# A change to a kernel

A Trainium2 kernel in raw Bass. Each change is traced through the code before it is run; then its result is given, and at the end why.

## The kernel

This version passes the check below. Parts that the changes do not touch are left out, as marked.

~~~python
from contextlib import ExitStack
import numpy as np
import concourse.bass as bass
from concourse import mybir
F32 = mybir.dt.float32
BF16 = mybir.dt.bfloat16
I32 = mybir.dt.int32
ACT = mybir.ActivationFunctionType
ALU = mybir.AluOpType
AX = mybir.AxisListType
NB, T, D, H = 8, 512, 128, 16
DH = D // H
HB = 3
TT = T // 128
G, J = 4, 4
QUADS = G * TT
EPS = 1e-5
PARTS = 3
HALF = DH // 2
PROD = 6 * DH
SH = 96
KROWS = SH + PARTS
BIG = -3.0e38
LA, LB = 0, 1
JOBS = 2 * NB
OROW = 32
SUMROW = DH
# ... lines 28 to 35 left out
class Turn:
    def __init__(self, layer, t, t0):
        self.layer, self.t, self.t0 = layer, t, t0
        self.job, self.job0 = layer * NB + t, layer * NB + t0
        self.front_a = layer == LA and t0 + 2 < NB
        self.tail = self.job0 > 0
        self.front_b = 2 <= self.job0 < NB + 2
        self.b_a = t + 2
        self.b_b = self.job - 2
        prev = self.job - 1
        self.tail_layer = LA if self.job0 <= NB else LB
        self.tail_b = prev - self.tail_layer * NB
# ... lines 48 to 58 left out
    def number(self, name):
        base = PROLOGUE_STEPS
        for job in range(self.job0):
            base += len(Turn(job // NB, job % NB, job % NB).order)
        return base + self.order[name] + len(self.order) * (self.t - self.t0)
    def group_after(self, g, ahead):
        if g + ahead < G:
            return self.layer, self.t, g + ahead
        if self.job0 == JOBS - 1:
            return None
        if self.layer == LA and self.t0 == NB - 1:
            return LB, 0, g + ahead - G
        return self.layer, self.t + 1, g + ahead - G
class LastTail:
    job, tail_layer, tail_b = JOBS, LB, NB - 1
    def number(self, name):
        last = Turn(LB, NB - 1, NB - 1)
        return last.number(last_name(last)) + 1 + TAIL_ORDER.index(name)
def last_name(turn):
    return max(turn.order, key=turn.order.get)
PROLOGUE = ["norm_A0", "qk_even_A0", "qk_odd_A0", "v_A0",
            "norm_A1", "qk_even_A1", "qk_odd_A1", "v_A1", "shift_first"]
# ... lines 81 to 87 stand in the diff
def turns(eng, body):
    for layer, (lo, hi) in ((LA, LOOP_A), (LB, LOOP_B)):
        for t in range(lo):
            body(Turn(layer, t, t))
        with eng.Fori(lo, hi) as t:
            body(Turn(layer, t, lo))
        for t in range(hi, NB):
            body(Turn(layer, t, t))
# ... lines 96 to 102 stand in the diff
            return ctx.enter_context(nc.sbuf_tensor(name, shape, dt))
        def pb(name, shape):
            return ctx.enter_context(nc.psum_tensor(name, shape, F32))
        def sem(name):
            return ctx.enter_context(nc.semaphore(name))
        parts_dram = [nc.dram_tensor(f"parts_{n}", (NB, 2, PARTS, 2, HALF * H, T), BF16).ap() for n in "ab"]
        recip_dram = nc.dram_tensor("recip", (H, T), F32).ap()
        x_all = sb("x_all", [128, NB, TT, D])
        v_all = sb("v_all", [128, NB, TT, D])
        qr = sb("qr", [128, G, J, T], BF16)
# ... lines 113 to 121 stand in the diff
        recips = sb("recips", [128, T // 8])
        recip_cols = sb("recip_cols", [128, T])
        attn_t = sb("attn_t", [128, T])
# ... lines 125 to 141 left out
        wqkv = {"A": sb("wqkv_a", [128, 3, D]), "B": sb("wqkv_b", [128, 3, D])}
# ... lines 143 to 145 left out
        bout = sb("bout", [128, D])
        w_int = [sb(f"w_int{n}", [128, HB * 128], I32) for n in range(3)]
        wg = sb("wg", [128, HB * 128])
# ... lines 149 to 157 stand in the diff
        wait_here = sb("wait_here", [128, 2])
        ps_t = [pb(f"ps_t{n}", [128, T]) for n in range(2)]
# ... lines 160 to 165 stand in the diff
        k_filled = sem("k_filled")
        vaug_filled = sem("vaug_filled")
        half_filled = sem("half_filled")
        cast = sem("cast")
        step_written = sem("step_written")
# ... lines 171 to 183 stand in the diff
        recip_done = sem("recip_done")
        recip_stored, recip_loaded = sem("recip_stored"), sem("recip_loaded")
        attn_scaled = sem("attn_scaled")
        ln_stats = {k: sem(f"ln_stats_{k}") for k in kinds}
        ln_aggr = {k: sem(f"ln_aggr_{k}") for k in kinds}
        ln_eps = {k: sem(f"ln_eps_{k}") for k in kinds}
        ln_rstd = {k: sem(f"ln_rstd_{k}") for k in kinds}
        ln_done = {k: sem(f"ln_done_{k}") for k in kinds}
        bias_added = sem("bias_added")
        high_done = {k: sem(f"high_done_{k}") for k in "AB"}
        mid_done = {k: sem(f"mid_done_{k}") for k in "AB"}
        rest_done = sem("rest_done_B")
        low_done = {k: sem(f"low_done_{k}") for k in "AB"}
        rope_mul, rope_done = sem("rope_mul"), sem("rope_done")
# ... lines 198 to 204 stand in the diff
            return (qt + 1) * 128 if layer == LB else T
        block = ctx.enter_context(nc.Block())
        @block.sync
        def _(sp):
            x_v = x.rearrange("b (i p) d -> p b i d", p=128)
            out_v = out.rearrange("b (i p) d -> p b i d", p=128)
            sp.dma_start(x_all[:, 0, :, :], x_v[:, 0, :, :]).then_inc(x_first, 16)
            sp.dma_start(identf[:, :], ident).then_inc(loaded["ident"], 16)
            sp.dma_start(wqkv["A"][:, :, :], w_qkv_a).then_inc(loaded["qkv_a"], 16)
            sp.dma_start(bqk[:, :], b_qk_a).then_inc(loaded["qkv_a"], 16)
            sp.dma_start(bv[:, :], b_v_a.partition_broadcast(128)).then_inc(loaded["qkv_a"], 16)
# ... lines 216 to 228 stand in the diff
                for side in range(2):
                    sp.dma_start(parts_dram[layer][b, side].rearrange("s e p t -> p (s e) t"),
                                 qk_parts[kind][64 * side:64 * side + 64, :, :, :]
                                 .rearrange("p s e t -> p (s e) t")).then_inc(parts_stored[layer], 16)
            def load_rows(group, number):
                layer, b, g = group
                if not_met(QUADS * (number - G + 1)):
                    sp.wait_ge(st_ready, QUADS * (number - G + 1))
                if g == 0:
                    sp.wait_ge(parts_stored[layer], 16 * PARTS_DMAS * (b + 1))
# ... lines 239 to 242 left out
                for part, count in ((0, 3), (1, 2), (2, 1)):
                    rows = count * DH
                    sp.dma_start(qr[row:row + rows, g, :, :], q[0:rows, heads, :]).then_inc(rows_loaded[g], 16)
                    k_part = k[DH * part:DH * part + DH, heads, :].unsqueeze(0)
                    sp.dma_start(kr[row:row + rows, g, :, :],
# ... lines 248 to 257 stand in the diff
                    if not_met(job):
                        sp.wait_ge(attn_scaled, job)
                for j in range(J):
# ... lines 261 to 268 stand in the diff
                sp.wait_ge(recip_stored, 16 * (job + 1))
                src = recip_dram.unsqueeze(1).broadcast_to([H, DH, T])
                sp.dma_start(recip_cols[:, :], src).then_inc(recip_loaded, 16)
            def store_out(b, down):
                sp.wait_ge(step_read, down + 1)
                sp.dma_start(out_v[:, b, :, :], x_all[:, b, :, :]).then_inc(out_stored, 16)
            def body(turn):
                first = G * turn.job
                for g in range(G):
                    group = turn.group_after(g, 3)
                    if group:
# ... lines 280 to 290 stand in the diff
                        store_parts(LB, turn.b_b)
                if turn.tail and turn.tail_layer == LB:
                    store_out(turn.tail_b, turn.number("down"))
            store_parts(LA, 0)
            for g in range(3):
                if g == 0:
# ... lines 297 to 304 stand in the diff
            store_out(NB - 1, LastTail().number("down"))
            sp.wait_ge(out_stored, 16 * NB)
        @block.tensor
        def _(pe):
            def step_bank(number):
                if not_met(number):
                    pe.wait_ge(step_read, number)
            def transpose_norm(kind, count, number):
                step_bank(number)
                pe.wait_ge(ln_done[kind], count)
                for i in range(TT):
                    mm = nc.tensor.transpose(ps_step[:, 128 * i:128 * i + 128], normed[kind][:, i, :], identf[:, :])
                mm.then_inc(step_written, 1)
            def project_qk(kind, e, number):
                step_bank(number)
                nc.tensor.matmul(ps_step[:, :], wqkv[kind][:, e, :], normed_t[kind][:, :],
                                 start=True, stop=True).then_inc(step_written, 1)
            def project_v(kind, number):
                step_bank(number)
                for i in range(TT):
                    mm = nc.tensor.matmul(ps_step[:, 128 * i:128 * i + 128],
# ... lines 326 to 336 stand in the diff
                for i in range(TT):
                    mm = nc.tensor.matmul(ps_step[:, 128 * i:128 * i + 128], attn_t[:, 128 * i:128 * i + 128],
                                          wout[turn.tail_layer][:, :], start=True, stop=True)
                mm.then_inc(step_written, 1)
            def project_hidden(w, hb, number):
                step_bank(number)
                nc.tensor.matmul(ps_step[:, :], w[:, 128 * hb:128 * hb + 128], normed_t["mid"][:, :],
                                 start=True, stop=True).then_inc(step_written, 1)
            def down_proj(number):
                step_bank(number)
                for i in range(TT):
                    for hb in range(HB):
                        mm = nc.tensor.matmul(ps_step[:, 128 * i:128 * i + 128],
# ... lines 350 to 352 left out
            def step(turn, u, half):
# ... lines 354 to 379 left out
                elif name.startswith("gate"):
                    project_hidden(wg, int(name[-1]), number)
                elif name.startswith("up"):
# ... lines 383 to 389 stand in the diff
                    pe.wait_ge(rows_loaded[g], 16 * ROWS_DMAS * (job + 1))
                if not_met(number - 1):
                    pe.wait_ge(max_done, number - 1)
                bank = ps_s[pair]
                keys = last_key(layer, qt)
                for n in range(2):
                    j = 2 * pair + n
# ... lines 397 to 403 stand in the diff
                if not_met(number - 1):
# ... lines 405 to 422 stand in the diff
                                          probs[:, kb % 2, j, q0:T], start=kb == 0, stop=kb == TT - 1)
                mm.then_inc(pv_done, 1)
            def body(turn):
                for u in range(QUADS):
                    g, kb = divmod(u, TT)
# ... lines 428 to 434 stand in the diff
                    if group:
                        scores(group[0], group[2], kb, 0, ahead, turn.job + (g >= 2))
# ... lines 437 to 441 left out
                    step(turn, u, 1)
                    if turn.job0 or u:
# ... lines 444 to 450 stand in the diff
            project_qk("A", 1, 2)
            project_v("A", 3)
            for qt in range(TT):
# ... lines 454 to 461 left out
                else:
                    project_v("A", 7)
            for qt in range(TT):
# ... lines 465 to 471 stand in the diff
            weigh_values(LB, G - 1, TT - 1, QUADS * JOBS - 1, G * JOBS - 1)
            last = LastTail()
# ... lines 474 to 484 left out
        def _(act):
# ... lines 486 to 488 left out
            def high_part_a(e, b, number):
# ... lines 490 to 492 left out
                nc.scalar.activation(qk_parts["A"][:, 0, e, :], ps_step[:, :], ACT.Identity,
                                     bias=bqk[:, e:e + 1]).then_inc(high_done["A"], 1)
            def mid_part(kind, b, odd=None):
                if kind == "A":
                    act.wait_ge(step_read, odd + 1)
                else:
                    act.wait_ge(rest_done, b + 1)
                nc.scalar.copy(qk_parts[kind][:, 1, :, :], qk_rest[kind][:, :, :]).then_inc(mid_done[kind], 1)
            def raw_b(e, b, number):
                act.wait_ge(step_written, number + 1)
                act.wait_ge(rope_mul, 2 * b)
                nc.scalar.copy(qk_raw[:, e, :], ps_step[:, :]).then_inc(step_read, 1)
            def high_part_b(b):
# ... lines 506 to 519 stand in the diff
            def copy_o(g, job):
                act.wait_ge(pv_done, TT * (G * job + g + 1))
                if not_met(16 * O_DMAS * (2 * job + g // 2)):
                    act.wait_ge(o_moved[g % 2], 16 * O_DMAS * (2 * job + g // 2))
                nc.scalar.copy(o_raw[:, g % 2, :], ps_o[:, :]).then_inc(o_copied, 1)
            def exp(layer, kb, j, quad):
                unit = J * quad + j
                q0 = first_query(layer, kb)
                act.wait_ge(st_ready, unit + 1)
# ... lines 529 to 531 left out
                nc.scalar.activation(probs[:, kb % 2, j, q0:T], ps_t[j % 2][:, q0:T], ACT.Exp,
                                     scale=1.0 if layer == LA else float(DH) ** -0.5).then_inc(exp_done, 1)
            def step(turn, u, half):
                name = turn.steps.get((u, half))
                if name is not None:
# ... lines 537 to 549 left out
                    elif name == "qk_odd_B":
                        raw_b(1, turn.b_b, number)
# ... lines 552 to 558 stand in the diff
                    quad = QUADS * turn.job + u
                    exp(turn.layer, kb, 0, quad)
                    exp(turn.layer, kb, 1, quad)
                    if kb == 1 and (turn.job0 or g):
                        copy_o((g - 1) % G, turn.job - (g == 0))
# ... lines 564 to 571 stand in the diff
                        high_part_b(turn.b_b)
                    if u == HIGH_B_QUAD + 2 and turn.front_b:
                        mid_part("B", turn.b_b)
                    step(turn, u, 1)
            act.wait_ge(loaded["qkv_a"], 48)
            for b in range(2):
                copy_norm("A", 4 * b)
# ... lines 579 to 586 stand in the diff
            copy_norm("mid", last.number("norm_mid"))
            for hb in range(HB):
                tanh(JOBS - 1, hb, last.number(f"gate{hb}"))
# ... lines 590 to 601 stand in the diff
                dve.wait_ge(ln_aggr[kind], count)
                nc.vector.tensor_scalar_add(var_eps[kind][:, :], meanvar[kind][:, :, 1], EPS).then_inc(ln_eps[kind], 1)
            def rest_part_a(e, b):
                dve.wait_ge(high_done["A"], 2 * b + e + 1)
                if not_met(b):
                    dve.wait_ge(low_done["A"], b)
                nc.vector.scalar_tensor_tensor(out=qk_rest["A"][:, e, :], in0=ps_step[:, :], scalar=bqk[:, e:e + 1],
                                               in1=qk_parts["A"][:, 0, e, :], op0=ALU.add,
                                               op1=ALU.subtract).then_inc(step_read, 1)
            def copy_v(layer, b, number):
                dve.wait_ge(step_written, number + 1)
                dst = v_all[:, b, :, :]
                src = ps_step[:, :].rearrange("p (i d) -> p i d", i=TT)
                if layer == LA:
                    op = nc.vector.tensor_tensor(dst, src, bv[:, :].unsqueeze(1).broadcast_to([128, TT, D]), ALU.add)
                else:
# ... lines 618 to 635 stand in the diff
                dve.wait_ge(tanh_done, count)
                nc.vector.scalar_tensor_tensor(out=gate_act[:, :], in0=tanh_g[:, :], scalar=1.0, in1=ps_step[:, :],
                                               op0=ALU.add, op1=ALU.mult).then_inc(step_read, 1)
            def up(hb, number):
                dve.wait_ge(step_written, number + 1)
                nc.vector.tensor_tensor(hidden[:, hb, :], ps_step[:, :], gate_act[:, :], ALU.mult).then_inc(step_read, 1)
            def reciprocals(job):
                for half in range(2):
                    dve.wait_ge(o_moved[half], 16 * O_DMAS * (G // 2) * (job + 1))
                nc.vector.reciprocal(recips[:, :], sums[:, :]).then_inc(recip_done, 1)
# ... lines 646 to 652 stand in the diff
                if name is not None:
                    number = turn.number(name)
# ... lines 655 to 665 left out
                    elif name == "down":
                        residual(turn.tail_b, number)
                    elif name.startswith("gate"):
# ... lines 669 to 676 stand in the diff
                    group = turn.group_after(g, 2)
                    pairs = 2 * (QUADS * turn.job + u + 2 * TT)
# ... lines 679 to 683 left out
                    if u == 0 and turn.front_b:
                        norm_stats("B", turn.b_b, turn.b_b + 1)
                    if u == RECIP_QUAD[turn.layer] and turn.tail:
# ... lines 687 to 709 stand in the diff
                        maxima(LA, g, qt, pair, 2 * TT * g + 2 * qt + pair)
                    if g == 0:
                        if qt == 1:
                            rest_part_a(0, 1)
                        elif qt == 2:
# ... lines 715 to 724 stand in the diff
            residual(NB - 1, last.number("out_proj"))
            norm_stats("mid", NB - 1, JOBS)
            for hb in range(HB):
                gate(JOBS - 1, hb)
                up(hb, last.number(f"up{hb}"))
# ... lines 730 to 746 stand in the diff
                                        ALU.add).then_inc(bias_added, 1)
            def copy_values(group, number):
                layer, b, g = group
                if not_met(TT * (number - G + 1)):
                    pool.wait_ge(pv_done, TT * (number - G + 1))
                src = v_all[:, b, :, J * DH * g:J * DH * (g + 1)].rearrange("p i (j d) -> p i j d", j=J)
                nc.gpsimd.tensor_copy(vaug[:, g, :, :, 0:DH], src).then_inc(vaug_copied, 1)
            def low_part(kind, b):
# ... lines 755 to 767 stand in the diff
                nc.gpsimd.tensor_tensor(qk_rot[:, 1, :], by_sin[:, 0, :], by_cos[:, 1, :],
                                        ALU.add).then_inc(rope_done, 1)
            def rest_part_b(b):
                pool.wait_ge(high_done["B"], b + 1)
                nc.gpsimd.tensor_tensor(qk_rest["B"][:, :, :], qk_rot[:, :, :], qk_parts["B"][:, 0, :, :],
                                        ALU.subtract).then_inc(rest_done, 1)
# ... lines 774 to 808 stand in the diff
            nc.gpsimd.memset(kr[SH:128, :, :, :], 1.0).then_inc(k_filled, 1)
            pool.wait_ge(k_filled, 2)
# ... lines 811 to 814 left out
            nc.gpsimd.memset(vaug[:, :, :, :, SUMROW:SUMROW + 1], 1.0).then_inc(vaug_filled, 1)
            pool.wait_ge(vaug_filled, 2)
            pool.wait_ge(step_read, 4)
# ... lines 818 to 821 left out
            pool.wait_ge(step_read, 8)
            pool.wait_ge(loaded["rest"], 16 * REST_DMAS)
            add_bias(0)
            add_bias(1)
            turns(pool, body)
# ... lines 827 to 833 stand in the diff
    q, k = _by_pairs(wq), _by_pairs(wk)
    return np.ascontiguousarray(np.stack([np.concatenate([q[:, 0], k[:, 0]], 1),
# ... lines 836 to 842 left out
def kernel(L0_attn_a_x, L0_attn_a_w1, L0_attn_a_b1, L0_attn_a_w2, L0_attn_a_b2, L0_attn_b_wq, L0_attn_b_wk,
# ... lines 844 to 848 left out
    wd = np.asarray(L0_ffn_w_down)
    cos, sin = _rope_tables()
    later = np.arange(128)[None, :] > np.arange(128)[:, None]
    mask_s = np.where(later, np.float32(BIG), np.float32(0.0))
    arrays = dict(
# ... lines 854 to 860 left out
        w_out_b=np.asarray(L0_attn_b_wo).T,
        w_gate=np.asarray(L0_ffn_w_gate).T,
# ... lines 863 to 869 stand in the diff
        a = np.ascontiguousarray(arrays[name])
        ins[f"in_{name}"] = a
# ... lines 872 to 876 left out
~~~

## The check

Each version is built for the chip and then run in the instruction-level simulator with its race detector on. The run must end, and the outputs must be finite and agree with the reference within bounds. A version can fail by a data race, a semaphore race, a deadlock, NaN or inf, wrong values, a read of memory that it has not written, or a refusal by the build. The simulator fills memory that was never written with NaN and refuses most reads of bytes that still belong to an earlier tile.

## Change 1, to the kernel above

~~~diff
--- before.py
+++ after.py
@@ -81,7 +81,7 @@
 PROLOGUE_STEPS = len(PROLOGUE)
 RECIP_QUAD = {LA: 2, LB: 3}
 HIGH_B_QUAD = 9
-REST_DMAS = 11
+REST_DMAS = 10
 CASTS = 5
 LOOP_A = (2, 6)
 LOOP_B = (2, 7)
@@ -96,7 +96,7 @@
 def not_met(count):
     return not isinstance(count, int) or count > 0
 def hybrid_block_kernel(nc, x, w_qkv_a, b_qk_a, b_v_a, w_out_a, b_out_a, w_qkv_b, w_out_b,
-                        w_gate, w_up, w_down, ident, mask_s, mask_t, rope_cos, rope_sin, out):
+                        w_gate, w_up, w_down, ident, mask_s, rope_cos, rope_sin, out):
     ctx = ExitStack()
     with ctx:
         def sb(name, shape, dt=F32):
@@ -113,9 +113,11 @@
         kr = sb("kr", [128, G, J, T], BF16)
         vaug = sb("vaug", [128, G, TT, J, OROW])
         probs = sb("probs", [128, 2, J, T])
-        negmax = sb("negmax", [128, 2, J, TT])
-        shift_rest = sb("shift_rest", [16, 128])
-        shift_parts = sb("shift_parts", [16, PARTS, 128], BF16)
+        negmax = sb("negmax", [128, J, TT])
+        negmax_rest = sb("negmax_rest", [128, J, TT])
+        negmax_cols = sb("negmax_cols", [128, 128], BF16)
+        negmax_parts = negmax_cols[:, 0:PARTS * J * TT].rearrange("p (s j q) -> p s j q", s=PARTS, j=J)
+        shift_rows = sb("shift_rows", [PARTS * J * TT, 128], BF16)
         o_raw = sb("o_raw", [128, 2, T])
         o_cols = sb("o_cols", [128, T])
         sums = sb("sums", [128, T // 8])
@@ -149,9 +151,9 @@
         wu = sb("wu", [128, HB * 128])
         wd = sb("wd", [128, HB * 128])
         identf = sb("identf", [128, 128])
-        masks_f = sb("masks_f", [128, 2, 128])
+        mask_f = sb("mask_f", [128, 128])
         identb = sb("identb", [128, 128], BF16)
-        masks_b = sb("masks_b", [128, 2, 128], BF16)
+        mask_b = sb("mask_b", [128, 128], BF16)
         cosines = sb("cosines", [128, T])
         sines = sb("sines", [128, T])
         minus_half = sb("minus_half", [128, TT])
@@ -160,6 +162,7 @@
         ps_s = [pb(f"ps_s{n}", [128, 2, T]) for n in range(2)]
         ps_o = pb("ps_o", [128, T])
         ps_step = pb("ps_step", [128, T])
+        ps_step_b = ps_step[:, :].bitcast(BF16)
         x_first, x_others = sem("x_first"), sem("x_others")
         loaded = {n: sem(f"loaded_{n}") for n in ("ident", "qkv_a", "rest")}
         q_zeroed = sem("q_zeroed")
@@ -171,13 +174,13 @@
         step_read = sem("step_read")
         st_ready = sem("st_ready")
         exp_done = sem("exp_done")
+        masked = sem("masked")
         pv_done = sem("pv_done")
         s_ready = sem("s_ready")
         max_done = sem("max_done")
         rows_loaded = [sem(f"rows_loaded{g}") for g in range(G)]
         vaug_copied = sem("vaug_copied")
-        shift_high, shift_mid = sem("shift_high"), sem("shift_mid")
-        shift_low = sem("shift_low")
+        shift_split = sem("shift_split")
         shift_loaded = sem("shift_loaded")
         o_copied = sem("o_copied")
         o_moved = [sem(f"o_moved{n}") for n in range(2)]
@@ -198,7 +201,7 @@
         parts_stored = [sem("parts_stored_a"), sem("parts_stored_b")]
         tanh_done = sem("tanh_done")
         out_stored = sem("out_stored")
-        ROWS_DMAS, SHIFT_DMAS, O_DMAS, PARTS_DMAS = 6, PARTS, 2 * J, 2
+        ROWS_DMAS, O_DMAS, PARTS_DMAS = 6, J + 1, 2
         def first_query(layer, kb):
             return kb * 128 if layer == LB else 0
         def last_key(layer, qt):
@@ -216,13 +219,11 @@
             rest = [(bout[:, :], b_out_a.partition_broadcast(128)), (wout[LA][:, :], w_out_a),
                     (wqkv["B"][:, :, :], w_qkv_b), (wout[LB][:, :], w_out_b),
                     (w_int[0][:, :], w_gate), (w_int[1][:, :], w_up), (w_int[2][:, :], w_down),
-                    (masks_f[:, 0, :], mask_s), (masks_f[:, 1, :], mask_t),
+                    (mask_f[:, :], mask_s),
                     (cosines[:, :], rope_cos), (sines[:, :], rope_sin)]
             assert len(rest) == REST_DMAS
-            for b in range(1, NB):
-                sp.dma_start(x_all[:, b, :, :], x_v[:, b, :, :]).then_inc(x_others, 16)
-            for dst, src in rest:
-                sp.dma_start(dst, src).then_inc(loaded["rest"], 16)
+            sp.dma_start(x_all[:, 1:NB, :, :].rearrange("p b i d -> p (b i) d"),
+                         x_v[:, 1:NB, :, :].rearrange("p b i d -> p (b i) d")).then_inc(x_others, 16)
             def store_parts(layer, b):
                 kind = "AB"[layer]
                 sp.wait_ge(low_done[kind], b + 1)
@@ -248,10 +249,8 @@
                                  k_part.broadcast_to([count, DH, J, T])).then_inc(rows_loaded[g], 16)
                     row += rows
             def load_shift(g, number):
-                sp.wait_ge(shift_low, number + 1)
-                for part in range(PARTS):
-                    sp.dma_start(qr[SH + part:SH + part + 1, g, :, :],
-                                 shift_parts[:, part, :]).then_inc(shift_loaded, 16)
+                sp.wait_ge(step_read, number + 1)
+                sp.dma_start(qr[SH:KROWS, g, :, :], shift_rows[:, :]).then_inc(shift_loaded, 16)
             def move_o(g, number, job):
                 sp.wait_ge(o_copied, number + 1)
                 if g == 0:
@@ -261,8 +260,8 @@
                     h = J * g + j
                     src = o_raw[OROW * j:OROW * j + DH, g % 2, :]
                     sp.dma_start(o_cols[DH * h:DH * h + DH, :], src).then_inc(o_moved[g % 2], 16)
-                    src = o_raw[OROW * j + SUMROW:OROW * j + SUMROW + 1, g % 2, :]
-                    sp.dma_start(sums[8 * h:8 * h + 8, :], src).then_inc(o_moved[g % 2], 16)
+                src = o_raw[SUMROW:128:OROW, g % 2, :]
+                sp.dma_start(sums[8 * J * g:8 * J * (g + 1), :], src).then_inc(o_moved[g % 2], 16)
             def spread_recips(job):
                 sp.wait_ge(recip_done, job + 1)
                 sp.dma_start(recip_dram.rearrange("h (c t) -> (h c) t", c=8), recips[:, :]).then_inc(recip_stored, 16)
@@ -280,11 +279,11 @@
                         load_rows(group, first + g + 3)
                     if turn.job0 or g:
                         move_o((g - 1) % G, first + g - 1, turn.job - (g == 0))
+                    group = turn.group_after(g, 1)
+                    if group:
+                        load_shift(group[2], turn.number(f"shift{g}"))
                     if g == 0 and turn.tail:
                         spread_recips(turn.job - 1)
-                    group = turn.group_after(g, 1)
-                    if group:
-                        load_shift(group[2], first + g + 1)
                     if g == 1 and turn.front_a:
                         store_parts(LA, turn.b_a)
                     if g == 3 and turn.front_b:
@@ -297,8 +296,10 @@
                     sp.wait_ge(q_zeroed, 1)
                     sp.wait_ge(k_filled, 2)
                 load_rows((LA, 0, g), g)
+            for dst, src in rest:
+                sp.dma_start(dst, src).then_inc(loaded["rest"], 16)
             store_parts(LA, 1)
-            load_shift(0, 0)
+            load_shift(0, 8)
             turns(sp, body)
             move_o(G - 1, G * JOBS - 1, JOBS - 1)
             spread_recips(JOBS - 1)
@@ -326,11 +327,10 @@
                                           normed_t[kind][:, 128 * i:128 * i + 128], wqkv[kind][:, 2, :],
                                           start=True, stop=True)
                 mm.then_inc(step_written, 1)
-            def transpose_max(parity, number_of_group, number):
+            def transpose_max(number_of_group, number):
                 step_bank(number)
-                pe.wait_ge(max_done, 2 * TT * (number_of_group + 1))
-                src = negmax[:, parity, :, :].rearrange("p j q -> p (j q)")
-                nc.tensor.transpose(ps_step[0:16, 0:128], src, identf[:, :]).then_inc(step_written, 1)
+                pe.wait_ge(shift_split, 4 * (number_of_group + 1))
+                nc.tensor.transpose(ps_step_b[:, 0:128], negmax_cols[:, :], identb[:, :]).then_inc(step_written, 1)
             def out_proj(turn, number):
                 step_bank(number)
                 pe.wait_ge(attn_scaled, turn.job)
@@ -383,7 +383,7 @@
                     project_hidden(wu, int(name[-1]), number)
                 elif name.startswith("shift"):
                     g = int(name[-1])
-                    transpose_max((g + 1) % 2, G * turn.job + g + 1, number)
+                    transpose_max(G * turn.job + g + 1, number)
             def scores(layer, g, qt, pair, number_of_group, job):
                 number = 2 * TT * number_of_group + 2 * qt + pair
                 if qt == 0 and pair == 0:
@@ -397,7 +397,7 @@
                     mm = nc.tensor.matmul(bank[:, n, 0:keys], qr[0:SH, g, j, 128 * qt:128 * qt + 128],
                                           kr[0:SH, g, j, 0:keys], start=True, stop=layer == LA)
                     if layer == LB:
-                        mm = nc.tensor.matmul(bank[:, n, keys - 128:keys], identb[:, :], masks_b[:, 0, :],
+                        mm = nc.tensor.matmul(bank[:, n, keys - 128:keys], identb[:, :], mask_b[:, :],
                                               start=False, stop=True)
                 mm.then_inc(s_ready, 1)
             def scores_t(layer, g, kb, j, number):
@@ -405,18 +405,17 @@
                     pe.wait_ge(exp_done, number - 1)
                 q0 = first_query(layer, kb)
                 bank = ps_t[j % 2]
-                mm = nc.tensor.matmul(bank[:, q0:T], kr[0:KROWS, g, j, 128 * kb:128 * kb + 128],
-                                      qr[0:KROWS, g, j, q0:T], start=True, stop=layer == LA)
-                if layer == LB:
-                    mm = nc.tensor.matmul(bank[:, q0:q0 + 128], identb[:, :], masks_b[:, 1, :],
-                                          start=False, stop=True)
-                mm.then_inc(st_ready, 1)
+                nc.tensor.matmul(bank[:, q0:T], kr[0:KROWS, g, j, 128 * kb:128 * kb + 128],
+                                 qr[0:KROWS, g, j, q0:T], start=True, stop=True).then_inc(st_ready, 1)
             def weigh_values(layer, g, kb, quad, number_of_group):
                 if kb == 0:
                     if not_met(number_of_group):
                         pe.wait_ge(o_copied, number_of_group)
                     pe.wait_ge(vaug_copied, number_of_group + 1)
-                pe.wait_ge(exp_done, J * (quad + 1))
+                if layer == LA:
+                    pe.wait_ge(exp_done, J * (quad + 1))
+                else:
+                    pe.wait_ge(masked, quad - QUADS * NB + 1)
                 q0 = first_query(layer, kb)
                 for j in range(J):
                     mm = nc.tensor.matmul(ps_o[OROW * j:OROW * j + OROW, q0:T], vaug[:, g, kb, j, :],
@@ -428,7 +427,7 @@
                     quad = QUADS * turn.job + u
                     group = turn.group_after(g, 2)
                     if kb == 0:
-                        pe.wait_ge(shift_loaded, 16 * SHIFT_DMAS * (G * turn.job + g + 1))
+                        pe.wait_ge(shift_loaded, 16 * (G * turn.job + g + 1))
                     ahead = G * turn.job + g + 2
                     scores_t(turn.layer, g, kb, 0, J * quad)
                     scores_t(turn.layer, g, kb, 1, J * quad + 1)
@@ -444,7 +443,7 @@
                         before = (u - 1) % QUADS
                         weigh_values(turn.layer if u else turn.tail_layer, before // TT, before % TT,
                                      quad - 1, G * turn.job + g - (kb == 0))
-            pe.wait_ge(loaded["ident"], 16)
+            pe.wait_ge(cast, 1)
             transpose_norm("A", 1, 0)
             pe.wait_ge(loaded["qkv_a"], 48)
             project_qk("A", 0, 1)
@@ -465,7 +464,7 @@
                 for pair in range(2):
                     scores(LA, 1, qt, pair, 1, 0)
                 if qt == 0:
-                    transpose_max(0, 0, 8)
+                    transpose_max(0, 8)
             pe.wait_ge(cast, CASTS)
             pe.wait_ge(loaded["rest"], 16 * REST_DMAS)
             turns(pe, body)
@@ -506,14 +505,10 @@
                 act.wait_ge(rope_done, 2 * (b + 1))
                 act.wait_ge(parts_stored[LB], 16 * PARTS_DMAS * b)
                 nc.scalar.copy(qk_parts["B"][:, 0, :, :], qk_rot[:, :, :]).then_inc(high_done["B"], 1)
-            def shift_high_part(number_of_group, number):
+            def copy_shift(number_of_group, number):
                 act.wait_ge(step_written, number + 1)
-                if not_met(16 * SHIFT_DMAS * number_of_group):
-                    act.wait_ge(shift_loaded, 16 * SHIFT_DMAS * number_of_group)
-                nc.scalar.copy(shift_parts[:, 0, :], ps_step[0:16, 0:128]).then_inc(shift_high, 1)
-            def shift_mid_part(number):
-                act.wait_ge(step_read, number + 1)
-                nc.scalar.copy(shift_parts[:, 1, :], shift_rest[:, :]).then_inc(shift_mid, 1)
+                act.wait_ge(shift_loaded, 16 * number_of_group)
+                nc.scalar.copy(shift_rows[:, :], ps_step_b[0:PARTS * J * TT, 0:128]).then_inc(step_read, 1)
             def tanh(job, hb, number):
                 act.wait_ge(step_written, number + 1)
                 nc.scalar.activation(tanh_g[:, :], ps_step[:, :], ACT.Tanh, scale=0.5).then_inc(tanh_done, 1)
@@ -552,7 +547,7 @@
                     elif name.startswith("gate"):
                         tanh(turn.job - 1, int(name[-1]), number)
                     elif name.startswith("shift"):
-                        shift_high_part(G * turn.job + int(name[-1]) + 1, number)
+                        copy_shift(G * turn.job + int(name[-1]) + 1, number)
             def body(turn):
                 for u in range(QUADS):
                     g, kb = divmod(u, TT)
@@ -564,8 +559,6 @@
                     step(turn, u, 0)
                     exp(turn.layer, kb, 2, quad)
                     exp(turn.layer, kb, 3, quad)
-                    if kb == 1 and turn.group_after(g, 1):
-                        shift_mid_part(turn.number(f"shift{g}"))
                     if u == 3 and turn.front_a:
                         mid_part("A", turn.b_a, turn.number("qk_odd_A"))
                     if u == HIGH_B_QUAD and turn.front_b:
@@ -579,8 +572,7 @@
                 high_part_a(0, b, 4 * b + 1)
                 high_part_a(1, b, 4 * b + 2)
                 mid_part("A", b, 4 * b + 2)
-            shift_high_part(0, 8)
-            shift_mid_part(8)
+            copy_shift(0, 8)
             turns(act, body)
             copy_o(G - 1, JOBS - 1)
             last = LastTail()
@@ -590,12 +582,11 @@
         @block.vector
         def _(dve):
             def norm_stats(kind, b, count):
-                nc.vector.memset(wait_here[:, 0:1], 0.0)
                 for i in range(TT):
                     op = nc.vector.bn_stats(stats[kind][:, i, :], x_all[:, b, i, :])
                 op.then_inc(ln_stats[kind], 1)
                 dve.wait_ge(ln_stats[kind], count)
-                nc.vector.memset(wait_here[:, 1:2], 0.0)
+                nc.vector.memset(wait_here[:, 0:1], 0.0)
                 for i in range(TT):
                     op = nc.vector.bn_aggr(meanvar[kind][:, i, :], stats[kind][:, i, :])
                 op.then_inc(ln_aggr[kind], 1)
@@ -618,18 +609,22 @@
                     dve.wait_ge(vaug_copied, G * (b + 1))
                     op = nc.vector.tensor_copy(dst, src)
                 op.then_inc(step_read, 1)
-            def shift_rest_part(number_of_group):
-                dve.wait_ge(shift_high, number_of_group + 1)
-                nc.vector.tensor_tensor(shift_rest[:, :], ps_step[0:16, 0:128], shift_parts[:, 0, :],
-                                        ALU.subtract).then_inc(step_read, 1)
-            def shift_low_part(number_of_group):
-                dve.wait_ge(shift_mid, number_of_group + 1)
-                nc.vector.tensor_tensor(shift_parts[:, 2, :], shift_rest[:, :], shift_parts[:, 1, :],
-                                        ALU.subtract).then_inc(shift_low, 1)
+            def split_maxima(number_of_group):
+                before = 4 * number_of_group
+                high, mid, low = (negmax_parts[:, n, :, :] for n in range(PARTS))
+                dve.wait_ge(max_done, 2 * TT * (number_of_group + 1))
+                nc.vector.tensor_copy(high, negmax[:, :, :]).then_inc(shift_split, 1)
+                dve.wait_ge(shift_split, before + 1)
+                nc.vector.tensor_tensor(negmax_rest[:, :, :], negmax[:, :, :], high, ALU.subtract).then_inc(shift_split, 1)
+                dve.wait_ge(shift_split, before + 2)
+                nc.vector.tensor_copy(mid, negmax_rest[:, :, :]).then_inc(shift_split, 1)
+                dve.wait_ge(shift_split, before + 3)
+                nc.vector.tensor_tensor(low, negmax_rest[:, :, :], mid, ALU.subtract).then_inc(shift_split, 1)
             def residual(b, number):
                 dve.wait_ge(step_written, number + 1)
                 nc.vector.tensor_tensor(x_all[:, b, :, :], ps_step[:, :].rearrange("p (i d) -> p i d", i=TT),
                                         x_all[:, b, :, :], ALU.add).then_inc(step_read, 1)
+                dve.wait_ge(x_first, 16)
                 dve.wait_ge(step_read, number + 1)
             def gate(job, hb):
                 count = HB * job + hb + 1
@@ -646,7 +641,7 @@
             def maxima(layer, g, qt, pair, number):
                 keys = last_key(layer, qt)
                 dve.wait_ge(s_ready, number + 1)
-                nc.vector.tensor_reduce(negmax[:, g % 2, 2 * pair:2 * pair + 2, qt], ps_s[pair][:, :, 0:keys],
+                nc.vector.tensor_reduce(negmax[:, 2 * pair:2 * pair + 2, qt], ps_s[pair][:, :, 0:keys],
                                         AX.X, ALU.max, negate=True).then_inc(max_done, 1)
             def step(turn, u, half):
                 name = turn.steps.get((u, half))
@@ -669,8 +664,6 @@
                         gate(turn.job - 1, int(name[-1]))
                     elif name.startswith("up"):
                         up(int(name[-1]), number)
-                    elif name.startswith("shift"):
-                        shift_rest_part(G * turn.job + int(name[-1]) + 1)
             def body(turn):
                 for u in range(QUADS):
                     g, kb = divmod(u, TT)
@@ -687,23 +680,21 @@
                         reciprocals(turn.job - 1)
                     if group:
                         maxima(group[0], group[2], kb, 1, pairs + 1)
-                    if kb == 1 and turn.group_after(g, 1):
-                        shift_low_part(G * turn.job + g + 1)
+                        if kb == TT - 1:
+                            split_maxima(G * turn.job + g + 2)
                     step(turn, u, 1)
-            nc.vector.memset(qr[:, :, :, :].rearrange("p g j t -> p (g j t)").bitcast(F32), 0.0).then_inc(q_zeroed, 1)
             dve.wait_ge(x_first, 16)
             norm_stats("A", 0, 1)
+            nc.vector.memset(negmax_cols[:, :].bitcast(F32), 0.0)
+            dve.wait_ge(loaded["ident"], 16)
+            nc.vector.tensor_copy(identb[:, :], identf[:, :]).then_inc(cast, 1)
+            nc.vector.memset(qr[:, :, :, :].rearrange("p g j t -> p (g j t)").bitcast(F32), 0.0).then_inc(q_zeroed, 1)
             dve.wait_ge(loaded["qkv_a"], 48)
             rest_part_a(0, 0)
             rest_part_a(1, 0)
             copy_v(LA, 0, 3)
-            dve.wait_ge(x_others, 16 * (NB - 1))
+            dve.wait_ge(x_others, 16)
             norm_stats("A", 1, 2)
-            dve.wait_ge(loaded["rest"], 16 * REST_DMAS)
-            for dst, src, scale in ((wg, w_int[0], 1.0 / 127.0), (wu, w_int[1], 1.0 / 127.0), (wd, w_int[2], 0.5 / 127.0)):
-                nc.vector.tensor_scalar(dst[:, :], src[:, :], scale, None, ALU.mult).then_inc(cast, 1)
-            nc.vector.tensor_copy(identb[:, :], identf[:, :]).then_inc(cast, 1)
-            nc.vector.tensor_copy(masks_b[:, :, :], masks_f[:, :, :]).then_inc(cast, 1)
             for g in range(2):
                 for qt in range(TT):
                     for pair in range(2):
@@ -715,10 +706,11 @@
                             rest_part_a(1, 1)
                         elif qt == 3:
                             copy_v(LA, 1, 7)
-                    elif qt == 0:
-                        shift_rest_part(0)
-                    elif qt == 1:
-                        shift_low_part(0)
+                split_maxima(g)
+            dve.wait_ge(loaded["rest"], 16 * REST_DMAS)
+            for dst, src, scale in ((wg, w_int[0], 1.0 / 127.0), (wu, w_int[1], 1.0 / 127.0), (wd, w_int[2], 0.5 / 127.0)):
+                nc.vector.tensor_scalar(dst[:, :], src[:, :], scale, None, ALU.mult).then_inc(cast, 1)
+            nc.vector.tensor_copy(mask_b[:, :], mask_f[:, :]).then_inc(cast, 1)
             turns(dve, body)
             reciprocals(JOBS - 1)
             last = LastTail()
@@ -730,17 +722,21 @@
             residual(NB - 1, last.number("down"))
         @block.gpsimd
         def _(pool):
-            def norm(kind, b, count):
+            def norm_1(kind, b, count):
                 pool.wait_ge(ln_eps[kind], count)
                 nc.gpsimd.tensor_tensor(rstd[kind][:, :, 0], var_eps[kind][:, :], minus_half[:, :],
                                         ALU.pow).then_inc(ln_rstd[kind], 1)
                 mean = meanvar[kind][:, :, 0:1].broadcast_to([128, TT, D])
                 nc.gpsimd.tensor_tensor(centred[kind][:, :, :], x_all[:, b, :, :], mean,
                                         ALU.subtract).then_inc(ln_rstd[kind], 1)
+            def norm_2(kind, count):
                 pool.wait_ge(ln_rstd[kind], 2 * count)
                 nc.gpsimd.tensor_tensor(normed[kind][:, :, :], centred[kind][:, :, :],
                                         rstd[kind][:, :, :].broadcast_to([128, TT, D]),
                                         ALU.mult).then_inc(ln_done[kind], 1)
+            def norm(kind, b, count):
+                norm_1(kind, b, count)
+                norm_2(kind, count)
             def add_bias(b):
                 nc.gpsimd.tensor_tensor(x_all[:, b, :, :], x_all[:, b, :, :],
                                         bout[:, :].unsqueeze(1).broadcast_to([128, TT, D]),
@@ -755,13 +751,14 @@
                 pool.wait_ge(mid_done[kind], b + 1)
                 nc.gpsimd.tensor_tensor(qk_parts[kind][:, 2, :, :], qk_rest[kind][:, :, :], qk_parts[kind][:, 1, :, :],
                                         ALU.subtract).then_inc(low_done[kind], 1)
-            def rope(b, odd):
+            def rope_1(b, odd):
                 pool.wait_ge(step_read, odd + 1)
                 both = [128, 2, T]
                 nc.gpsimd.tensor_tensor(by_cos[:, :, :], qk_raw[:, :, :], cosines[:, :].unsqueeze(1).broadcast_to(both),
                                         ALU.mult).then_inc(rope_mul, 1)
                 nc.gpsimd.tensor_tensor(by_sin[:, :, :], qk_raw[:, :, :], sines[:, :].unsqueeze(1).broadcast_to(both),
                                         ALU.mult).then_inc(rope_mul, 1)
+            def rope_2(b):
                 pool.wait_ge(rope_mul, 2 * (b + 1))
                 nc.gpsimd.tensor_tensor(qk_rot[:, 0, :], by_cos[:, 0, :], by_sin[:, 1, :],
                                         ALU.subtract).then_inc(rope_done, 1)
@@ -774,35 +771,50 @@
             def scale_attn(job):
                 pool.wait_ge(recip_loaded, 16 * (job + 1))
                 nc.gpsimd.tensor_tensor(attn_t[:, :], o_cols[:, :], recip_cols[:, :], ALU.mult).then_inc(attn_scaled, 1)
+            def mask(kb, quad):
+                pool.wait_ge(exp_done, J * (quad + 1))
+                nc.gpsimd.tensor_tensor(wait_here[:, 1:2], minus_half[:, 0:1], minus_half[:, 1:2], ALU.mult)
+                diagonal = probs[:, kb % 2, :, 128 * kb:128 * kb + 128]
+                nc.gpsimd.affine_select(out=diagonal, in_=diagonal, compare_op=ALU.is_ge, fill=0.0, base=0,
+                                        pattern=[[0, J], [1, 128]], channel_multiplier=-1).then_inc(masked, 1)
             def body(turn):
                 first = G * turn.job
+                late = turn.layer == LB
                 if turn.front_a:
-                    norm("A", turn.b_a, turn.b_a + 1)
+                    norm_1("A", turn.b_a, turn.b_a + 1)
+                    norm_2("A", turn.b_a + 1)
                     add_bias(turn.b_a)
-                for g in range(G):
+                for u in range(QUADS):
+                    g, kb = divmod(u, TT)
                     group = turn.group_after(g, 3)
-                    if group:
+                    if kb == 1 and group:
                         copy_values(group, first + g + 3)
-                    if g == 0:
-                        if turn.front_b:
-                            norm("B", turn.b_b, turn.b_b + 1)
-                        if turn.tail:
-                            scale_attn(turn.job - 1)
-                        if turn.front_a:
-                            low_part("A", turn.b_a)
-                            pool.wait_ge(step_read, turn.number("v_A") + 1)
-                    elif g == 1:
-                        if turn.tail and turn.layer == LA:
-                            norm("mid", turn.tail_b, turn.job)
-                        if turn.front_b:
-                            rope(turn.b_b, turn.number("qk_odd_B"))
-                        if turn.tail and turn.layer == LB:
-                            norm("mid", turn.tail_b, turn.job)
-                    elif g == 2:
-                        if turn.front_b:
+                    if turn.front_b:
+                        if u == 1:
+                            norm_1("B", turn.b_b, turn.b_b + 1)
+                        elif u == 2:
+                            norm_2("B", turn.b_b + 1)
+                        elif u == 6:
+                            rope_1(turn.b_b, turn.number("qk_odd_B"))
+                        elif u == 7:
+                            rope_2(turn.b_b)
+                        elif u == 10:
                             rest_part_b(turn.b_b)
+                        elif u == 12:
                             low_part("B", turn.b_b)
                             pool.wait_ge(step_read, turn.number("v_B") + 1)
+                    if turn.tail:
+                        if u == (5 if late else 3):
+                            scale_attn(turn.job - 1)
+                        elif u == (8 if late else 5):
+                            norm_1("mid", turn.tail_b, turn.job)
+                        elif u == (9 if late else 6):
+                            norm_2("mid", turn.job)
+                    if u == 4 and turn.front_a:
+                        low_part("A", turn.b_a)
+                        pool.wait_ge(step_read, turn.number("v_A") + 1)
+                    if turn.layer == LB:
+                        mask(kb, QUADS * turn.job + u)
             nc.gpsimd.memset(minus_half[:, :], -0.5).then_inc(half_filled, 1)
             nc.gpsimd.memset(kr[:, :, :, :].rearrange("p g j t -> p (g j t)").bitcast(F32), 0.0).then_inc(k_filled, 1)
             pool.wait_ge(k_filled, 1)
@@ -827,7 +839,7 @@
             scale_attn(JOBS - 1)
             norm("mid", NB - 1, JOBS)
 _NAMES = ["x", "w_qkv_a", "b_qk_a", "b_v_a", "w_out_a", "b_out_a", "w_qkv_b", "w_out_b",
-          "w_gate", "w_up", "w_down", "ident", "mask_s", "mask_t", "rope_cos", "rope_sin"]
+          "w_gate", "w_up", "w_down", "ident", "mask_s", "rope_cos", "rope_sin"]
 def _by_pairs(w):
     return w.reshape(w.shape[0], H, HALF, 2).transpose(0, 3, 2, 1).reshape(w.shape[0], 2, HALF * H)
 def _qkv(wq, wk, wv):
@@ -863,7 +875,7 @@
         w_up=np.asarray(L0_ffn_w_up).T,
         w_down=wd.T.reshape(HB, 128, D).transpose(1, 0, 2).reshape(128, HB * D),
         ident=np.eye(128, dtype=np.float32),
-        mask_s=mask_s, mask_t=mask_s.T, rope_cos=cos, rope_sin=sin)
+        mask_s=mask_s, rope_cos=cos, rope_sin=sin)
     nc = _bacc.Bacc("TRN2", target_bir_lowering=False, num_devices=1)
     ins, args = {}, []
     for name in _NAMES:
~~~

### Trace

1. The hunks, in order.
- `REST_DMAS` 11→10, `mask_t` dropped, mask buffers become `mask_f`, `mask_b`.
- `negmax` loses its parity axis. New: `negmax_rest`, `negmax_cols` [128,128] BF16, `shift_rows` [48,128] BF16, `ps_step_b`.
- `masked` and `shift_split` are new semaphores; `shift_high`, `shift_mid`, `shift_low` go. `O_DMAS` 2*J→J+1.
- SP: one merged `x_others` DMA, the rest DMAs moved behind the first three `load_rows`, one shift DMA, one sums DMA, `load_shift` ahead of `spread_recips`.
- PE: bf16 `transpose_max`, no mask matmul in `scores_t`, `weigh_values` waits on `masked` in layer B.
- ACT: `copy_shift` replaces two functions. DVE: `split_maxima`, moved casts and memsets.
- Pool: `mask`, norm and rope split in halves, body walks 16 quads.

2. Constants. DH=8, TT=4, T=512, SUMROW=8, KROWS=99. The rest list holds bout, two wout, wqkv B, three w_int, one mask, cosines and sines: 10. Casts are identb 1, weights 3, mask_b 1: 5 = `CASTS`. `move_o` issues 4 column DMAs and one sums DMA: 5 = J+1. `o_raw[8:128:32]` takes partitions 8, 40, 72, 104 through dim 0, 4×512 elements; `sums[32g:32g+32]` is 32×64, the same 2048, and row 32g+8j belongs to head 4g+j. These agree.

3. Merged x load. `x_v` steps 128*D for i and 512*D for b, so (b i) folds into one stride; `x_all` is contiguous there. One DMA gives 16, and DVE waits for 16. Closed by `dve.wait_ge(x_others, 16)`.

4. Shift layout. Column 16s+4j+q of `negmax_cols` becomes row 16s+4j+q of the transpose. The DMA into `qr[96:99, g, :, :]` walks s, j, then 512 queries; the source walks s, j, q, 128. Both are 6144 elements in the same order. The replaced DMA paired [1,4,512] with [16,128] in the same manner. The transpose output is bf16 from a bf16 input, even count, unit step, so each element lands at its own address as the Trainium skill on PSUM requires. ACT may read bf16 from PSUM.

5. Is any input column of the transpose unwritten? Columns 48 to 127 are zeroed by the fp32-bitcast memset before `split_maxima(0)`; DVE self-waits in `norm_stats("A", 1, 2)` lie between. PE waits `shift_split >= 4`. It does not arise.

6. Can DVE overwrite `negmax_cols` under a PE transpose? `split_maxima(n+1)` follows `max_done`, which follows `s_ready` of group n+1's last score. In the prologue `transpose_max(0, 8)` is issued after qt=0 of group 1, before qt=3. TensorE matmuls complete in program order. In the turns the split of group 4job+g+2 is at kb=3; the removed `shift_mid_part` at kb==1 after `step(turn, u, 0)` shows that the shift step comes no later than that. Closed by `s_ready`.

7. Single `negmax`. The subtract reading it is awaited through `shift_split >= before+2` before the next `maxima`. `negmax_rest` of the next group is written after a wait for 4(n+1)+1, which covers the low part of group n. Every same-engine read after write (high, rest, mid) has a wait. Closed.

8. Counts of the shift chain. Step 8: PE increments `step_written` to 9, ACT waits 9, copies and raises `step_read` to 9, SP waits 9. Group n's copy waits `shift_loaded >= 16*n`, so only one shift DMA is in flight. PE waits `16*(G*job+g+1)`. `shift_rows` is not rewritten early. DVE no longer increments for shift, so the count stays one per step. The slot in `qr` was last used four groups back, before the transpose in PE order.

9. Startup. PE waits `cast >= 1`; DVE makes identb after x_first and ident, neither needing PE. SP's `load_rows` waits `q_zeroed`, raised before `rest_part_a`. SP issues the rest DMAs after group 2 rows and before `store_parts(LA, 1)`; DVE waits for them only after the maxima of groups 0 and 1, and those need no rest data. No cycle.

10. Masking. The affine value is i − p with key p on partitions and query i along the free axis; `is_ge` keeps i ≥ p. The four j blocks share step 0 in the pattern. Blocks to the right of the diagonal are wholly allowed. An unmasked exponential could be large, but the select fills 0 without multiplying, and overflow would need a scaled difference near 88; nothing printed suggests it.

11. Mask ordering. Pool waits `exp_done >= J*(quad+1)`; PE waits `masked >= quad-127`; first layer B quad 128 gives 1, last 255 gives 128. At job 8, u=0 the previous quad uses `turn.tail_layer` = LA, so it waits on `exp_done`. Reuse of `probs` goes through `pv_done`, presumably in lines 529 to 531, left out; pv now follows the mask.

12. Dummy write to `wait_here[:, 1:2]`. Consecutive masks write it with no semaphore wait on Pool itself. Is it a race? Each Q7 core serves its own 16 partitions for every instruction and takes the next after its share, so no other core touches these bytes; nobody reads them. DVE now writes only column 0. `minus_half` was filled before the `k_filled` wait. How the detector judges this Pool write pair is not settled by the Trainium skill.

13. Deadlock through Pool. In layer B, `mask` for quad u blocks everything later on Pool, and PE at the end of u+1 needs it. `copy_values` at kb=1 waits `pv_done` reached at kb=0. `rope_1` at u=6 needs `qk_odd_B` read by PE quad 7; `rope_2` at 7 precedes ACT's `high_part_b` at 9, then `rest_part_b` at 10, ACT mid at 11, `low_part` at 12. `scale_attn` at 5 follows `RECIP_QUAD` 3. `norm_2("mid")` at 9 must precede the norm_mid step. The counts with printed quads fit; the step positions are in lines 28 to 35, left out.

14. In layer A with front_b, u=6 runs `rope_1` before `norm_2("mid")`, while the earlier text ran the whole mid norm first. Could PE's norm_mid step wait on Pool while Pool waits for `qk_odd_B`? Only if norm_mid precedes `qk_odd_B` in the order, which is left out. The question stays open and gives the main residual risk. Similarly, `step_read` of v_A at u=4 precedes `norm_1("mid")` at 5, as before.

15. `norm_stats` without the first memset: `residual` ends with `dve.wait_ge(step_read, number + 1)`, so bn_stats reads finished data. The added `x_first` wait is already met.

16. Weighing. No printed line yields a failure. The riskiest new accesses are the in-place mask on `probs`, closed by `pe.wait_ge(masked, ...)`, and `negmax_cols` reuse, closed by `s_ready`. Remaining risks are the Pool order against the unseen step table, a hang, and then the repeated dummy write. The forecast is a pass.

Verdict before the run: it passes the check (chance of passing: 69 in 100).

### Result

The version produced NaN or inf.

~~~text
NonfiniteError: dt.float32@ps_t0_set:[[512, 128], [1, 512]]_acted has 138 nonfinite elements, 0.2105712890625%
~~~

## Trying a fix

The message reports 138 nonfinite values in the activation of `ps_t0`, 0.21057 percent of 128 x 512. Of the readers shown, only `exp` takes that bank. A sparse set fits overflow better than a bad shift. The shift row holds the maximum over allowed keys, because `scores` still adds the mask. The change drops the mask matmul from `scores_t`, so future keys in the diagonal block reach `ACT.Exp` with a positive, unbounded difference. A full 512-column output in layer B means kb 0, the likely tile. Step 10 dismissed this; `mask` selects 0 only after the infinity exists. A repair can make those scores hugely negative before `exp`. Swapping the operands, `mask_b` stationary and `identb` moving, yields the transposed mask without `mask_t`. Clamping `probs` on Pool would come too late.

~~~diff
--- before.py
+++ after.py
@@ -406,6 +406,10 @@
                 q0 = first_query(layer, kb)
                 bank = ps_t[j % 2]
-                nc.tensor.matmul(bank[:, q0:T], kr[0:KROWS, g, j, 128 * kb:128 * kb + 128],
-                                 qr[0:KROWS, g, j, q0:T], start=True, stop=True).then_inc(st_ready, 1)
+                mm = nc.tensor.matmul(bank[:, q0:T], kr[0:KROWS, g, j, 128 * kb:128 * kb + 128],
+                                      qr[0:KROWS, g, j, q0:T], start=True, stop=layer == LA)
+                if layer == LB:
+                    mm = nc.tensor.matmul(bank[:, q0:q0 + 128], mask_b[:, :], identb[:, :],
+                                          start=False, stop=True)
+                mm.then_inc(st_ready, 1)
             def weigh_values(layer, g, kb, quad, number_of_group):
                 if kb == 0:
~~~

The product of transposed `mask_b` with the identity puts the finite value near -3.0e38 exactly where key exceeds query, so `exp` gives 0 there. `st_ready` still rises once per call, on the last matmul, and `CASTS` is awaited before the turns. No memory is added. The Pool select stays and rewrites zeros. What remains is what the first fault may have hidden: the Pool order against the unprinted step table, or a race on `wait_here`. Chance of passing: 82 in 100.

The patched version failed with a data race.

~~~text
RaceCondition: Single-core race (core 0)
WRITE(wait_here) without proper synchronization with prior op WRITE(wait_here) which is Pool instruction #168, but this WRITE is only synchronized with Pool instructions through #165.
Prior Instruction I-10020 :  PL TensorTensor wait:S[exp_done]>=516 out=[dt.float32@wait_here_set+1:[[2, 128], [1, 1]]] in=[dt.float32@minus_half_set:[[4, 128], [1, 1]], dt.float32@minus_half_set+1:[[4, 128], [1, 1]]] op=AluOpType.mult 
Current Instruction I-10028 :  PL TensorTensor wait:S[exp_done]>=520 out=[dt.float32@wait_here_set+1:[[2, 128], [1, 1]]] in=[dt.float32@minus_half_set:[[4, 128], [1, 1]], dt.float32@minus_half_set+1:[[4, 128], [1, 1]]] op=AluOpType.mult 
~~~

### A second try, on top of the first

The nonfinite report is gone, so its cause and patch held as far as this run went. Another fault that it hid now shows. The first Pool line in `mask` writes `wait_here[:, 1:2]` on every call. The prior write waits for `exp_done` 516, which is J * 129 and so quad 128; the current one waits for 520, quad 129. The prior write is Pool instruction 168, while the current one is known to follow only through 165. `exp_done` comes from ACT and does not cover that Pool write. Step 12 left this open; the `mask` added by change 1 sets it off. A repair can order each dummy write after the previous call. The preceding select increments `masked` after that write, so waiting for the earlier masks supplies this while keeping the dummy in front of the select.

~~~diff
--- before.py
+++ after.py
@@ -777,4 +777,6 @@
                 nc.gpsimd.tensor_tensor(attn_t[:, :], o_cols[:, :], recip_cols[:, :], ALU.mult).then_inc(attn_scaled, 1)
             def mask(kb, quad):
+                if not_met(quad - QUADS * NB):
+                    pool.wait_ge(masked, quad - QUADS * NB)
                 pool.wait_ge(exp_done, J * (quad + 1))
                 nc.gpsimd.tensor_tensor(wait_here[:, 1:2], minus_half[:, 0:1], minus_half[:, 1:2], ALU.mult)
~~~

Quad 128 needs no wait. Quad 129 waits for `masked` 1, from the select that follows the prior dummy write, and each later quad likewise counts all earlier selects. Every awaited increment is issued earlier on Pool, so the wait adds no cycle. In loops the count is the expression that `weigh_values` already uses, less one. The remaining risk is deeper in layer B: the Pool order against the unprinted step table, or another race not yet reached. Chance of passing: 80 in 100.

The patched version passed the check.

The pass confirms that the mask before `exp` removes the infinities and that the wait on `masked` satisfies the race detector; the patched version was not run on a chip. The mask matmul is a cure. The added wait orders more than the unread dummy needs. Freeing TensorE of that masking is given up, while `mask_t` stays gone. `mask` on Pool now only rewrites zeros, so it and its waits could go, with `weigh_values` back on `exp_done`.

## Why change 1 failed

A maximum bounds only the scores it was taken over; the rule is in the code. With scale 8^-0.5 = 0.354, a raw excess above about 251 passes fp32's limit near 88.7. In layer A the maximum covers every key. In layer B the transposed mask, added with `start=False, stop=True`, protected these lines before the change. The infinities lie where `affine_select` fills 0.0, so a chip might still give right outputs; that was not run.

The second message shows that the check wants a wait or an explicit drain between two writes of the same bytes even when both are Pool's. It does not ask this of every engine: the score matmul and the mask matmul of `scores_t` write the same columns on TensorE with no wait between them, and the patched version passes. Before the change no printed line of Pool wrote `wait_here`, and DVE's repeated writes had waits on `ln_stats` between them. By the Trainium skill on GPSIMD each core works through its own 16 partitions in turn, so the dummy pair, same column and same cores, should be harmless on a chip.

The trace in hindsight. Step 10 failed. It named the overflow and closed it with "nothing printed suggests it", which is an absence, not a bound. It also relied on the select filling 0 "without multiplying", although the check fails on an inf before Pool acts. No printed line limits a later key's excess, and the inputs' size is not printed, so the step should have stayed open. Step 16 then dropped it from the remaining risks.

Step 12 asked the right question about the repeated dummy write. Its account of the cores holds, but it left open how the detector judges the pair, and the second run settled that: it is reported as a race. The detector wants a wait or an explicit drain, whatever the cores do in turn.

The possible hang of step 14 is not borne out: the patched version keeps that Pool order and passes, with `mask` in it, so the Pool order of step 13 holds as well.

To carry over. When a causal mask moves from before the exponential to after it, check which keys the subtracted maximum covers; if it is the masked maximum, the masked entries have no bound and can become inf before they are zeroed. To pass this check, a dummy write that repeats on Pool also needs an explicit drain or a wait that covers the previous dummy write, such as one on a count raised by it or by a Pool compute instruction after it.
